# A change to a kernel

A Trainium2 kernel in raw Bass for eight cores. Each change is traced through the code before it is run; then its result is given, and at the end why.

## The inputs

From the reference program:

~~~python
kernel_name = 'mk_seq_postln_d1_jaxref_1024_1b75bf'
~~~

The reference program's inputs, by name, type and shape, before any split over the cores:

~~~text
L0_attn_x: float32 [8, 2048, 1024]
L0_attn_wq_w: float32 [1024, 1024]
L0_attn_wq_b: float32 [1024]
L0_attn_wk_w: float32 [1024, 1024]
L0_attn_wk_b: float32 [1024]
L0_attn_wv_w: float32 [1024, 1024]
L0_attn_wv_b: float32 [1024]
L0_attn_wo_w: float32 [1024, 1024]
L0_attn_wo_b: float32 [1024]
L0_ffn_wqkv: float32 [2, 1024, 1536]
L0_ffn_q_scale: float32 [2, 64]
L0_ffn_k_scale: float32 [2, 64]
L0_ffn_wo: float32 [2, 512, 1024]
L0_ffn_ln_g: float32 [2, 1024]
L0_ffn_ln_b: float32 [2, 1024]
L0_ffn_w1: float32 [2, 1024, 5460]
L0_ffn_b1: float32 [2, 5460]
L0_ffn_w2: float32 [2, 2730, 1024]
L0_ffn_b2: float32 [2, 1024]
~~~

## The kernel

This version passes the check below. Parts that the changes do not touch are left out, as marked.

~~~python
import contextlib
import collections
import itertools
import numpy as np
import ml_dtypes
import concourse.bass as bass
import concourse.mybir as mybir
from concourse.bass_utils import run_bass_kernel_spmd
F32 = mybir.dt.float32
BF16 = mybir.dt.bfloat16
AF = mybir.ActivationFunctionType
ALU = mybir.AluOpType
AX = mybir.AxisListType
BF = ml_dtypes.bfloat16
D = 1024
T = 2048
NT = T // 128
NF = D // 128
NP = 8
HD = 64
GSCALE = HD ** -0.5
LP = 4
WIN = 512
NW = T // WIN
HID = 2730
HIDP = 2816
NHC = HIDP // 128
QK_SCALE = 8.0
GOFF = 60.0
LOFF = 36.0
MASKED = -30000.0
SHUF_SWAP = [i ^ 1 for i in range(32)]
def _pair_perm():
    pp = np.empty(HD, np.int64)
    pp[0::2] = np.arange(32)
    pp[1::2] = np.arange(32) + 32
    return pp
def host_constants():
# ... lines 39 to 48 left out
    c["g_cos"] = np.tile(cos64, (2, 1)).astype(np.float32)
    c["g_sin"] = np.tile(sin64, (2, 1)).astype(np.float32)
# ... lines 51 to 57 left out
    def inter(even, odd):
        out = np.empty((64, T))
        out[0::2] = even; out[1::2] = odd
        return np.tile(out, (2, 1)).astype(np.float32)
# ... lines 62 to 64 left out
    c["xpos"] = np.ascontiguousarray(
        tabs.reshape(4, 128, NW, WIN).transpose(2, 1, 0, 3).reshape(NW, 128, 4 * WIN))
    kk = np.arange(128)[:, None]; qq = np.arange(128)[None, :]
    tri_u = np.where(qq >= kk, 0.0, MASKED).astype(np.float32)
# ... lines 69 to 75 left out
def prep_weights(inp):
# ... lines 77 to 79 left out
    def rows(a, k):
        m = a.shape[1]
        return np.ascontiguousarray(a.reshape(k, 128, m).transpose(1, 0, 2).reshape(128, k * m))
    def spread(v):
        return np.ascontiguousarray(np.broadcast_to(np.asarray(v).reshape(1, -1), (128, np.asarray(v).size)))
# ... lines 85 to 98 left out
    for l in range(2):
# ... lines 100 to 103 left out
        qs = np.tile(np.asarray(inp["L0_ffn_q_scale"][l])[perm], 2)
        ks = np.tile(np.asarray(inp["L0_ffn_k_scale"][l])[perm], 2)
# ... lines 106 to 122 left out
class Step:
    def __init__(self):
        self.tr = self.qk = self.nk = self.mlp = self.w2 = None
        self.av, self.segs, self.done, self.ex = [], [], [], []
MM = {"V": 8, "K": 8, "Q": 8, "s": 1, "W": 8, "X": 8, "v": 8, "k": 8, "q": 8, "o": 4, "h": 8, "Y": 8}
PAIR_JOBS = [("K", 0), ("K", 1), ("K", 2), ("s", 4), ("K", 3), ("s", 5), ("Q", 0), ("s", 6), ("Q", 1), ("s", 7),
             ("Q", 2), ("s", 0), ("Q", 3), ("s", 1), ("s", 2), ("s", 3)]
LAYER_TILES = [[(4, 0, 0, 512)], [(5, 128, 0, 384), (7, 384, 384, 128)], [(6, 256, 0, 256), (1, 0, 256, 256)],
               [(3, 0, 0, 512)], [(2, 0, 0, 384), (0, 0, 384, 128)]]
def layer_units(w):
    if w > 0:
        return LAYER_TILES
    return [LAYER_TILES[0], LAYER_TILES[1], LAYER_TILES[2][:1]]
class Plan:
    def __init__(self):
# ... lines 138 to 150 left out
        self.index = {j: g for g, j in enumerate(self.jobs)}
    def bank(self, job):
        if self.wide:
            self.turn = (self.turn + 1) % 4
            return 4 + self.turn
        return 13 - max(6, self.banks[-1]) if self.banks else 6
    def now(self):
        return len(self.steps)
    def push(self, kind, l, a, b, ready=0):
        self.queue.append((ready, (kind, l, a, b)))
        self.queue.sort(key=lambda j: 0 if j[1][0] in "hX" else 1 if j[1][0] == "o" else 2)
    def step(self, mm=0, qk=None, tr=None, mlp=None, w2=None, nk=None):
        s = Step()
        now = self.now()
        s.tr, s.qk, s.mlp, s.w2, s.nk = tr, qk, mlp, w2, nk
        while mm > 0:
            if self.open is None:
                i = next((i for i, (ready, _) in enumerate(self.queue) if ready <= now), None)
                if i is None or (len(s.done) > 1 and not self.wide):
                    break
                job = self.queue[i][1]
                if job[0] in "KQsV" and qk is not None and self.left.get(self.bank(job), -2) + 1 > now:
                    break
                self.queue.pop(i)
                self.open = [len(self.jobs), 0, MM[job[0]]]
                self.jobs.append(job)
                self.banks.append(self.bank(job))
            g, m0, end = self.open
            m1 = end if self.jobs[g][0] in "hX" or self.wide else min(end, m0 + mm)
            s.segs.append((g, m0, m1))
            mm -= 2 if self.jobs[g][0] in "hX" else m1 - m0
            if m1 == end:
                s.done.append(g)
                self.open = None
            else:
                self.open[1] = m1
        if qk is not None:
            self.pend.append(qk)
        first = qk is not None and self.pend and self.units[self.pend[0]][2] and self.units[self.pend[0]][0] > 0
        while len(self.pend) > (3 if first else 2) or (qk is None and nk is None and self.pend and not s.av):
            s.av.append(self.pend.pop(0))
            first = False
        s.ex = self.later.pop(now, [])
        if self.lns and self.lns[0][0] <= now:
            _, stage, t, kind = self.lns[0]
            l = max(stage - 1, 0)
            if t < 2 or (kind, l, t - 2, 0) in self.ended:
                self.lns.pop(0)
                s.ex.append(("L2", stage, t))
                self.push(kind, l, t, 0, now + (2 if t >= 12 and kind == "h" else 6 if kind == "X" and t < 11 else 3))
        self.steps.append(s)
        for g in s.done:
            self.ended[self.jobs[g]] = now
            self.left[self.banks[g]] = now + (2 if self.jobs[g][0] in "KQ" else 1)
            self.follow(self.jobs[g], now)
        for u in s.av:
            if self.units[u][-1]:
                self.closed(self.units[u][0], now)
        return s
    def mm_left(self):
        return sum(2 if j[0] in "hX" else MM[j[0]] for _, j in self.queue) + (self.open[2] - self.open[1] if self.open else 0)
# ... lines 212 to 226 left out
    def closed(self, n, now):
        kind, l, a, b = self.chunks[n]
        if kind == "g" and a == NP - 1:
            for t in range(4 * b, 4 * b + 4):
                for h in range(2):
                    self.push("W", 0, t, h, now + (8 if b < 3 else 6))
        elif kind == "l" and b == LP - 1 and a < NW - 1:
            for i in range(4):
                for h in range(2):
                    self.push("o", l, 4 * a + i, h, now + 3 + 4 * i)
    def load(self):
        for i in range(NT + 1):
            if i < NT:
                self.step(tr=i)
            if i > 0:
                self.push("V", 0, i - 1, 0)
# ... lines 243 to 248 left out
            while self.queue:
                self.step(8)
        for t in range(4):
            self.push("V", 0, t, 1)
            if t < 2:
                self.push("s", 0, 0, 7 - 4 * t)
        while self.queue:
            self.step(8)
    def attention(self):
        for p in range(NP - 2):
# ... lines 259 to 267 left out
        for p, j in ((7, 0), (7, 1), (6, 2), (7, 2), (6, 3), (7, 3)):
            n = len(self.chunks)
            self.chunks.append(("g", 0, p, j))
            for kt in range(NT):
                u = len(self.units)
                self.units.append((n, kt, kt == 0, kt == NT - 1))
                self.step(3, qk=u)
        while self.pend:
            self.step(8)
    def pairs(self, chunks, steps, most):
        total = self.mm_left()
        given = 0
        for s, ((p, j), kt) in enumerate(itertools.product(chunks, range(NT))):
# ... lines 281 to 285 left out
            want = min(total, -(-total * (s + 1) // steps))
            self.step(min(most, want - given), qk=u)
            given = total - self.mm_left()
        assert self.mm_left() == 0, (chunks, self.mm_left())
    def window_jobs(self, l, w):
        for c in range(LP):
            self.push("k", l, w, c)
            self.push("q", l, w, c)
            if c > 0 and c < 3:
                self.push("v", l, w, 2 * c - 2)
                self.push("v", l, w, 2 * c - 1)
    def norm(self, mm):
        if self.norms and self.norms[0][0] <= self.now():
            _, l, w, c = self.norms.pop(0)
            u = len(self.units)
            self.units.append((None, (l, w, c), False, False))
            self.later[self.now() + 1].append(("F", l, (w, c)))
            self.ended[("n", l, w, c)] = self.now()
            self.step(mm, nk=u)
    def layer(self, l):
        self.begin.append(self.now())
        self.wide = True
        self.window_jobs(l, 0)
        for w in range(NW):
            if w + 1 < NW:
                self.window_jobs(l, w + 1)
            rest = LP * len(layer_units(w))
            for c in range(LP):
                n = len(self.chunks)
                self.chunks.append(("l", l, w, c))
                tiles = layer_units(w)
                for i in range(len(tiles)):
                    while not self.unit_ready(l, w, c):
                        if self.norms and self.norms[0][0] <= self.now():
                            self.norm(8)
                        else:
                            self.step(8)
                    self.wide = False
                    fill = max(4, -(-self.mm_left() // rest))
                    rest -= 1
                    self.norm(fill // 2)
                    u = len(self.units)
                    self.units.append((n, i, i == 0, i == len(tiles) - 1))
                    self.step(fill, qk=u)
        while self.queue or self.open or self.pend:
            self.step(8)
        for t in range(12, 16):
            for h in range(2):
                self.push("o", l, t, h)
        while self.queue or self.open:
            self.step(8)
        first = [(cc, b) for cc in range(3) for b in range(3)]
        for cc, b in first:
            self.step(mlp=(l, cc, b))
            if any(ready <= self.now() for ready, _ in self.queue):
                self.step(8)
        while self.later or self.lns or self.queue:
            self.step(8)
        rest = [(cc, 3) for cc in range(3)] + [(cc, b) for cc in range(3, NHC) for b in range(4)]
        for cc, b in rest:
            self.step(mlp=(l, cc, b))
        for t in range(NT):
            self.step(w2=(l, t))
            if l == 0 and t > 0:
                self.push("Y", l, t - 1, 0)
                self.step(8)
            if l == 1:
                self.later[self.now()].append(("L1", 3, t))
                self.later[self.now()].append(("L2", 3, t))
        if l == 0:
            self.push("Y", l, NT - 1, 0)
            self.step(8)
        while self.later:
            self.step()
    def unit_ready(self, l, w, c):
        need = ("n", l, w, c)
        if self.wide and self.open is not None or ("v", l, w, 3) not in self.ended:
            return False
        return need in self.ended and self.ended[need] + 2 < self.now()
class Sems:
    def __init__(self, nc, es):
        self.nc, self.es = nc, es
    def add(self, *names):
        for n in names:
            self.__setattr__(n, self.es.enter_context(self.nc.semaphore(n)))
class Mem:
    pass
class Count:
    def __init__(self):
        self.n = 0
    def up(self):
        self.n += 1
        return 1
def build_nc():
    nc = bass.Bass("TRN2", target_bir_lowering=False)
    X = nc.dram_tensor("x", [T, D], F32, kind="ExternalInput").ap()
    OUT = nc.dram_tensor("out", [T, D], F32, kind="ExternalOutput").ap()
    dins = {}
    def din(name, shape, dt=F32):
        dins[name] = nc.dram_tensor(name, list(shape), dt, kind="ExternalInput").ap()
    for nm, shp in [("wqk", (NP, 128, NF * 256)), ("wv", (2, 128, NF * 512)), ("wo", (128, NF * D)),
                    ("bqk", (128, 4 * NP)), ("bv", (128, D)), ("bo", (128, D)),
                    ("g_cos", (128, T)), ("g_sin", (128, T)), ("xpos", (NW, 128, 4 * WIN)), ("zrow", (1, 512))]:
        din(nm, shp)
    din("ident", (128, 128), BF16)
# ... lines 391 to 398 left out
    spill_x2 = nc.dram_tensor("spill_x2", [T, D], F32, kind="Internal").ap()
    spill_x3 = nc.dram_tensor("spill_x3", [T, D], F32, kind="Internal").ap()
    spill_x1 = [nc.dram_tensor(f"spill_x1{l}", [T + 1, D], F32, kind="Internal").ap() for l in range(2)]
    plan = Plan()
    JOBS, INDEX, UNITS, CHUNKS, STEPS = plan.jobs, plan.index, plan.units, plan.chunks, plan.steps
    before, last, evicted, nv, ns = [], {}, [], 0, 0
    for g, job in enumerate(JOBS):
# ... lines 406 to 410 left out
        else:
            nv += 1
            evicted.append(("V", nv))
    lchunk = {c[1:]: n for n, c in enumerate(CHUNKS) if c[0] == "l"}
    gchunk = {c[2:]: n for n, c in enumerate(CHUNKS) if c[0] == "g"}
    NU = len(UNITS)
# ... lines 417 to 422 left out
    wide_last = [[max(g for g, j in enumerate(JOBS) if j[1] == l and j[0] in "vkqWX" and plan.banks[g] == b)
                  for b in (4, 5)] for l in range(2)]
    mlp_order = [[st.mlp[1:] for st in STEPS if st.mlp is not None and st.mlp[0] == l] for l in range(2)]
    NM = len(mlp_order[0])
    def mlp_pair(i):
        if i < 9:
            return i % 3, i - 3 if i >= 3 else None
        p = (i - 9) % 4
        if i - 9 >= 4:
            return p, i - 4
        return p, 6 + p if p < 3 else None
    mlp_last = [max(i for i in range(NM) if mlp_pair(i)[0] == p) for p in range(4)]
    chunk_end = [[max(i for i, (cc, b) in enumerate(mlp_order[l]) if cc == c) for c in range(NHC)] for l in range(2)]
    es = contextlib.ExitStack()
    with es:
        KB = 1024
        base = 3
        arena = es.enter_context(nc.sbuf_tensor("ARENA", [128, (207 - base) * KB // 4], F32)).ap()
        s = Sems(nc, es)
        m = Mem()
        def at(kb, elems, dt, p0=0, pn=128):
            size = 4 if dt == F32 else 2
            e0 = int((kb - base) * KB) // size
            return arena.bitcast(dt)[p0:p0 + pn, e0:e0 + elems]
        def small(name, cols, dt=F32):
            return es.enter_context(nc.sbuf_tensor(name, [128, cols], dt)).ap()
# ... lines 449 to 451 left out
        bqk = small("bqk_s", 4 * NP)
        b1c = small("b1_s", 2 * NHC)
        sc = [small(f"sc{i}", 4) for i in range(2)]
        mx = [small(f"mx{i}", 8) for i in range(2)]
# ... lines 456 to 465 left out
        PS = es.enter_context(nc.psum_tensor("PS", [128, 4096], F32)).ap()
        PSB = PS.bitcast(BF16)
        def bank(b, n=1):
            return PS[:, b * 512:(b + n) * 512]
        def bank16(b):
            return PSB[:, b * 1024:(b + 1) * 1024]
        m.XW = [at(3 + 8 * w, 4096, BF16).rearrange("p (c t) -> p c t", c=NF) for w in range(NW)]
        m.V = [[at(35 + 6 * p, 16 * 192, BF16)[:, i * 192:(i + 1) * 192] for i in range(NT)] for p in range(NP)]
        m.Vall = at(35, NP * NT * 192, BF16).rearrange("p (b c) -> p b c", c=192)
# ... lines 475 to 498 left out
        m.LNT = at(67, D, F32)
        m.kT = [[at(71 + 4 * w + c, 512, BF16) for c in range(LP)] for w in range(3)]
        m.vT = [[at(k, 768, BF16) for k in w] for w in ((83, 84.5, 87, 88.5), (91, 92.5, 95, 96.5), (99, 100.5, 109, 113))]
        m.oT = [[at(k, 512, BF16) for k in w] for w in ((86, 90, 94, 98), (102, 105, 106, 203))]
        m.TR = [at(k, 512, F32) for k in (103, 107, 111, 123)]
        m.qT = [[at(115 + 4 * w + c, 512, BF16) for c in range(LP)] for w in range(2)]
        m.LB = at(125, D, F32)
        m.TAB = [at(k, 4 * 512, F32) for k in (59, 131, 139, 131)]
# ... lines 507 to 511 left out
        m.W1 = [at(35 + 4 * i, NF * 256, BF16) for i in range(4)]
        m.H2 = [[at(51 + 22 * b + c, 512, BF16) for c in range(NHC)] for b in range(NW)]
        m.W2 = at(139, NHC * D, BF16)
        m.XM = [at(183 + 4 * i, D, F32) for i in range(3)]
        m.B2 = at(195, D, F32)
        m.GL = [at(199 + 2 * i, 512, F32) for i in range(3)]
        m.XB2 = [at(199 + 2 * i, D, BF16) for i in range(2)]
        m.X2R = [at(35 + 4 * i, D, F32) for i in range(4)]
        s.add("D_id", "D_c", "D_cs", "D_bv", "D_x0", "D_x1", "D_x2", "D_x3", "D_qk0", "D_qk1", "D_wv0", "D_wv1", "D_wo", "D_bo",
# ... lines 521 to 524 left out
              "S_xt", "S_exp", "S_pj", "S_sq", "S_ri", "S_rc", "S_rs", "S_gg", "S_own", "S_gel", "S_xb",
              "V_cst", "V_xc", "V_pj", "V_ra", "V_rb", "V_ta", "V_kq", "V_oe", "V_rs", "V_rc", "V_ot", "V_own", "V_g", "V_mv", "V_ln",
              "V_x0", "V_lb", "V_h2", "V_w2",
              "P_one", "P_kq", "P_sq", "P_ot", "P_xr", "P_xb", "P_tab", "P_ab", "P_own", "P_lone")
# ... lines 529 to 540 left out
        def exps(u):
            kind, l, a, b = CHUNKS[UNITS[u][0]]
            if valued[u] % 4 < 3:
                return m.P[valued[u] % 4]
            return P4[2 if kind == "l" else int(a >= 4)]
        def job_done(e, *job):
            e.wait_ge(s.T_pj, INDEX[job] + 1)
        def job_evicted(e, g):
            eng, n = evicted[g]
            if eng == "V":
                e.wait_ge(s.V_pj, n)
            else:
                e.wait_ge(s.S_pj, n)
        rope = {j: r for r, j in enumerate(j for j in JOBS if j[0] in "KQ")}
        rope_job = {r: j for j, r in rope.items()}
        def rope_index(p, idx):
            return rope[("Q", 0, p, idx) if idx < 4 else ("K", 0, p, idx - 4)]
        def lrope(l, w, r):
            return 32 * l + 8 * w + r
        def tab_ready(e, l, w):
            e.wait_ge(D_tab[w], 16 * ((2 * l + 1 + (w == 3)) if w % 2 else l + 1))
        def sums_used(e, n):
            if n < 32:
                e.wait_ge(s.P_ot, n + 1)
            else:
                e.wait_ge(s.V_ot, n - 31)
        def ln_index(stage, t):
            return 16 * stage + t
        def after_w2(e, l):
            e.wait_ge(s.T_w2, 16 * (l + 1))
        def sync_program(e):
# ... lines 572 to 592 left out
            e.dma_start(out=m.TAB[0], in_=dins["xpos"][0]).then_inc(s.D_tab0, 16)
            job_done(e, "Q", 0, NP - 1, 3)
            e.dma_start(out=m.BO, in_=dins["bo"]).then_inc(s.D_bo, 16)
            e.wait_ge(s.V_rb, 64)
# ... lines 597 to 611 left out
        def sync_layer(e, l):
            if l == 0:
                job_done(e, "W", 0, 15, 1)
                e.wait_ge(s.P_xr, 16)
            else:
# ... lines 617 to 624 left out
            e.dma_start(out=m.LB, in_=dins[f"l{l}_lb"]).then_inc(s.D_lc, 16)
            e.dma_start(out=b1c, in_=dins[f"l{l}_b1"]).then_inc(s.D_lc, 16)
            e.wait_ge(s.P_xb, 16)
            src = spill_x2 if l == 0 else spill_x3
            k0 = 4 + 4 * l
            for t in range(4):
# ... lines 631 to 633 left out
                e.dma_start(out=m.XR[t], in_=src[t * 128:(t + 1) * 128, :]).then_inc(D_xr[t], 16)
            for w in range(NW):
                if w == 1:
                    e.wait_ge(s.P_ab, lrope(l, 1, 7) + 1)
# ... lines 638 to 676 left out
        def gpsimd_program(e):
# ... lines 678 to 686 left out
            for now, st in enumerate(STEPS):
# ... lines 688 to 696 left out
                if st.qk is not None:
# ... lines 698 to 701 left out
                    if kind == "g" and a == NP - 1 and b == 0 and i == 6:
                        for t in range(4):
                            e.wait_ge(s.D_bo, 16)
                            e.wait_ge(D_xr[t], 16)
                            e.tensor_tensor(m.XR[t], m.XR[t], m.BO, ALU.add).then_inc(s.P_xr, xr.up())
                    if kind == "l" and b == 0 and i == 0 and a < NW - 1 and (l, a + 1) not in folded:
                        folded.append((l, a + 1))
                        gpsimd_fold(e, l, a + 1)
                for g in st.done:
                    kind, l, a, b = JOBS[g]
                    if kind in "KQ":
# ... lines 713 to 717 left out
                        if r >= 4:
                            k0, _, p0, c0 = rope_job[r - 4]
                            job_done(e, "s", 0, p0, c0 + (4 if k0 == "K" else 0))
                        e.wait_ge(s.P_kq, r + 1)
                        e.tensor_tensor(m.SQ[r % 4], dst, dst, ALU.mult).then_inc(s.P_sq, sq.up())
# ... lines 723 to 739 left out
                    elif kind == "W" and b == 1 and a == 15:
                        job_done(e, "W", 0, 15, 1)
                        for w in (1, 2):
                            gpsimd_ones(e, w)
                    if kind == "q" and a == NW - 1 and b == LP - 1:
                        for cc in range(4):
                            e.wait_ge(s.T_pj, g + 1)
                            e.dma_start(out=m.W1[cc], in_=dins[f"l{l}_w1"][cc]).then_inc(D_w1[cc], 16)
                for n in (UNITS[u][0] for u in st.av if UNITS[u][3] and CHUNKS[UNITS[u][0]][0] == "g"):
                    wait = 6 if n < 31 else 1
# ... lines 750 to 764 left out
                for what, stage, t in st.ex:
                    if what == "L2" and stage == 0:
                        e.wait_ge(s.V_ln, ln_index(0, t) + 1)
                        if t >= 2:
                            job_done(e, "X", 0, t - 2, 0)
                        e.tensor_copy(m.XB[t % 2], m.XR[t % 4]).then_inc(s.P_xb, xb.up())
                        if t + 4 < NT:
                            added.setdefault(now + 3, []).append(t + 4)
                for t in added.pop(now, []):
                    e.wait_ge(D_xr[t % 4], 16 * (t // 4 + 1))
                    e.tensor_tensor(m.XR[t % 4], m.XR[t % 4], m.BO, ALU.add).then_inc(s.P_xr, xr.up())
                if st.mlp is not None:
                    l, cc, b = st.mlp
                    i = mtile[l]
                    mtile[l] += 1
                    if i >= 9 and b == 3 and i == chunk_end[l][cc] and w1_next[l] < NHC:
                        nx = w1_next[l]
                        w1_next[l] += 1
                        e.wait_ge(s.T_g, NM * l + chunk_end[l][nx - 4] + 1)
                        e.dma_start(out=m.W1[nx % 4], in_=dins[f"l{l}_w1"][nx]).then_inc(D_w1[nx % 4], 16)
                    if i >= 9 and i - 9 < NHC:
                        k = i - 9
                        job_done(e, "h", l, 15, 0)
                        e.wait_ge(s.P_ab, 32 * (l + 1))
                        e.dma_start(out=m.W2[:, k * D:(k + 1) * D], in_=dins[f"l{l}_w2"][:, k * D:(k + 1) * D]).then_inc(s.D_w2, 16)
# ... lines 790 to 809 left out
        def gpsimd_weights(e, p):
            if p + 2 < NP:
                job_done(e, "Q", 0, p, 3)
                e.dma_start(out=m.WQK[p % 2], in_=dins["wqk"][p + 2]).then_inc(D_qk[p % 2], 16)
            if p == 3:
                job_done(e, "V", 0, 15, 1)
                e.dma_start(out=m.WO, in_=dins["wo"]).then_inc(s.D_wo, 16)
            if p == 4:
                e.wait_ge(s.T_av, 256)
                e.dma_start(out=m.LQK, in_=dins["l0_wqk"]).then_inc(s.D_lw, 16)
                e.dma_start(out=m.LV, in_=dins["l0_wv"]).then_inc(s.D_lw, 16)
        def gpsimd_layer(e, l):
            if l == 1:
                after_w2(e, 0)
            gpsimd_fold(e, l, 0)
            for w in range(1 if l == 0 else 3):
                gpsimd_ones(e, w)
        def gpsimd_ones(e, w):
            for i in range(4):
                e.memset(m.vT[w][i].rearrange("p (q c) -> p q c", q=4)[:, :, 64:128], 1.0).then_inc(s.P_lone, 1)
        def gpsimd_fold(e, l, w):
            e.wait_ge(s.D_sc, 64)
            tab_ready(e, l, w)
            for k in (3, 1):
                tab = m.TAB[w][:, k * 512:(k + 1) * 512]
                e.tensor_scalar(tab, tab, sc[l][:, k:k + 1], None, ALU.mult).then_inc(s.P_tab, 1)
        def tensor_program(e):
            mtile = [0, 0]
            e.wait_ge(s.D_id, 16)
            for st in STEPS:
# ... lines 840 to 853 left out
                for u in st.av:
                    tensor_values(e, u)
                if st.mlp is not None:
                    l, cc, b = st.mlp
                    i = mtile[l]
                    mtile[l] += 1
                    tensor_hidden(e, l, i, cc, b)
                if st.w2 is not None:
                    tensor_output(e, *st.w2)
        def tensor_scores(e, u):
            n, i, first, final = UNITS[u]
            kind, l, a, b = CHUNKS[n]
            S = bank(2 * (u % 2), 2)
# ... lines 867 to 892 left out
        def masked(w, i):
            if i == 0 or (i == 2 and w == 0):
                return [(0, 0, 128)]
            if i in (1, 2):
                return [(0, 0, 128), (384, 0 if i == 1 else 256, 128)]
            return [(384, 256, 128)] if i == 3 else [(256, 256, 256)]
        def tensor_sums(e, u):
            l, w, c = UNITS[u][1]
            S = bank(2 * (u % 2), 2)
            r = lrope(l, w, 2 * c)
            e.wait_ge(s.S_exp, u - 1)
            if u in layer_u0 and l == 1:
                e.wait_ge(s.V_w2, 16)
            e.wait_ge(s.S_sq, r + 2)
            e.matmul(S[:, 0:512], ones2, m.SQL[r % 4], start=True, stop=True)
            e.matmul(S[:, 512:1024], ones2, m.SQL[r % 4 + 1], start=True, stop=True).then_inc(s.T_qk, 1)
        def tensor_values(e, u):
            n, i, first, final = UNITS[u]
            kind, l, a, b = CHUNKS[n]
            P = exps(u)
            if first:
                e.wait_ge(s.V_oe, n)
                if kind == "l" and a == 0 and b == 0:
                    for g in wide_last[l]:
                        job_evicted(e, g)
            if kind == "g":
                if first and b == 0:
                    g = INDEX[("V", 0, NT - 1, a // 4)]
                    job_evicted(e, g)
                    e.wait_ge(s.P_one, 1)
                e.wait_ge(s.S_exp, u + 1)
                for h in range(2):
                    k = e.matmul(bank(4 + h), m.V[a][i][:, 64 * h:64 * h + 128], P[:, h * 512:(h + 1) * 512],
                                 start=first, stop=final)
                k.then_inc(s.T_av, 1)
            else:
                if first and b == 0:
                    job_evicted(e, INDEX[("v", l, a, 3)])
                    e.wait_ge(s.P_lone, 12 * l + 4 * min(a + 1, 3))
                e.wait_ge(s.S_exp, u + 1)
                tiles = layer_units(a)[i]
                for j, (kt, q0, col, width) in enumerate(tiles):
                    v = m.vT[(a if kt >= 4 else a - 1) % 3][kt % 4]
                    for h in range(2):
                        k = e.matmul(bank(4 + h)[:, q0:q0 + width], v[:, b * 192 + 64 * h:b * 192 + 64 * h + 128],
                                     P[:, h * 512 + col:h * 512 + col + width], start=first and j == 0,
                                     stop=final and j == len(tiles) - 1)
                k.then_inc(s.T_av, 1)
        def tensor_job(e, g, m0, m1):
            kind, l, a, b = JOBS[g]
            out = bank(plan.banks[g])
            out16 = bank16(plan.banks[g])
            if m0 == 0:
                if before[g] is not None:
                    job_evicted(e, before[g])
                if plan.banks[g] < 6:
                    if l == 0:
                        e.wait_ge(s.V_oe, 32)
                    else:
                        e.wait_ge(s.V_w2, 16)
# ... lines 953 to 977 left out
                for c in range(m0, m1):
                    k = e.matmul(out, m.OT[c][:, a * 128:(a + 1) * 128], m.WO[:, c * D + b * 512:c * D + (b + 1) * 512],
                                 start=c == 0, stop=c == 7)
            elif kind in "XhY":
                if m0 == 0:
                    if kind == "X":
                        e.wait_ge(s.P_xb, a + 1)
                    elif kind == "h":
                        e.wait_ge(s.V_ln, ln_index(l + 1, a) + 1)
                    else:
                        e.wait_ge(s.S_xb, a + 1)
                        if a < 2:
                            e.wait_ge(s.V_h2, NM)
                            e.wait_ge(s.S_gel, NM)
                src = {"X": m.XB, "h": m.HB, "Y": m.XB2}[kind][a % 2]
                for c in range(m0, m1):
                    k = e.transpose(out16[:, c * 128:(c + 1) * 128], src[:, c * 128:(c + 1) * 128], ident)
            elif kind in "vkq":
                if m0 == 0:
                    job_evicted(e, INDEX[("X" if l == 0 else "Y", 0, 4 * a + 3, 0)])
                    e.wait_ge(s.V_x0, l + 1)
                    e.wait_ge(s.D_lw, 32 * (l + 1))
                for c in range(m0, m1):
                    if kind == "v":
                        k = e.matmul(out, m.XW[a][:, c, b * 128:(b + 1) * 128], m.LV[:, c * 512:(c + 1) * 512],
                                     start=c == 0, stop=c == 7)
                    else:
                        col = c * D + b * 128 + (512 if kind == "k" else 0)
                        k = e.matmul(out, m.LQK[:, col:col + 128], m.XW[a][:, c, :], start=c == 0, stop=c == 7)
            elif kind == "o":
                if m0 == 0:
                    sums_used(e, lchunk[(l, a // 4, LP - 1)])
                    e.wait_ge(s.D_lo, 16 * (l + 1))
                for c in range(m0, m1):
                    k = e.matmul(out, m.oT[(a // 4) % 2][c][:, (a % 4) * 128:(a % 4 + 1) * 128],
                                 m.LO[:, c * D + b * 512:c * D + (b + 1) * 512], start=c == 0, stop=c == 3)
            if m1 == MM[kind]:
                k.then_inc(s.T_pj, 1)
        def tensor_hidden(e, l, i, cc, b):
            p, prev = mlp_pair(i)
            if i < 3:
                e.wait_ge(s.S_exp, layer_u1[l])
                e.wait_ge(s.V_oe, lchunk[(l, NW - 1, LP - 1)] + 1)
            if i == 12:
                job_evicted(e, INDEX[("h", l, 14, 0)])
                job_evicted(e, INDEX[("h", l, 15, 0)])
            if b == 0 or i < 9 or cc < 3:
                e.wait_ge(D_w1[cc % 4], 16 * ((6 if cc % 4 < 2 else 5) * l + cc // 4 + 1))
            if i < 3:
                job_evicted(e, INDEX[("h", l, 4 * b + 3, 0)])
            if b == 3 and cc < 3:
                job_evicted(e, INDEX[("h", l, 15, 0)])
            for ag in range(2):
                if prev is not None and ag == 0:
                    e.wait_ge(s.V_h2, NM * l + prev + 1)
                elif prev is not None:
                    e.wait_ge(s.S_gel, NM * l + prev + 1)
                for c in range(NF):
                    k = e.matmul(bank(2 * p + ag), m.W1[cc % 4][:, c * 256 + ag * 128:c * 256 + ag * 128 + 128],
                                 m.XW[b][:, c, :], start=c == 0, stop=c == 7)
                k.then_inc(s.T_a if ag == 0 else s.T_g, 1)
        def tensor_output(e, l, t):
            if t == 0:
                e.wait_ge(s.D_w2, 16 * NHC * (l + 1))
                e.wait_ge(s.V_h2, NM * (l + 1))
            if t < 3:
                e.wait_ge(s.S_gel, NM * l + mlp_last[t] + 1)
                e.wait_ge(s.V_h2, NM * l + mlp_last[t] + 1)
            else:
                e.wait_ge(s.V_w2, 16 * l + t - 2)
            for cc in range(NHC):
                for h in range(2):
                    k = e.matmul(bank(2 * (t % 3) + h), m.H2[t // 4][cc][:, (t % 4) * 128:(t % 4 + 1) * 128],
                                 m.W2[:, cc * D + h * 512:cc * D + (h + 1) * 512], start=cc == 0, stop=cc == NHC - 1)
            k.then_inc(s.T_w2, 1)
        def vector_program(e):
            own = Count()
            guard = Count()
            mtile = [0, 0]
            sums, recips, outs = {}, {}, {}
            e.memset(tiny, 1e-30).then_inc(s.V_cst, 1)
            e.memset(eps, 1e-5).then_inc(s.V_cst, 1)
            for now, st in enumerate(STEPS):
                for i in ((0, 1, 2) if st.tr == 0 else () if st.tr is None or st.tr + 2 >= NT else (st.tr + 2,)):
                    e.wait_ge(D_x[i % 4], 16 * (i // 4 + 1))
# ... lines 1063 to 1065 left out
                for n in outs.pop(now, []):
                    kind, l, a, b = CHUNKS[n]
                    if a >= 2:
                        job_done(e, "o", l, 4 * a - 5, 1)
                    e.wait_ge(s.S_rc, n - 31)
                    e.tensor_tensor(m.oT[a % 2][b][0:64, :], m.RA[n % 2][0:64, :], m.R[n % 2][0:64, :], ALU.mult)
                    e.tensor_tensor(m.oT[a % 2][b][64:128, :], m.RB[n % 2][64:128, :], m.R[n % 2][64:128, :],
                                    ALU.mult).then_inc(s.V_ot, 1)
                for u in (u for u in st.av if UNITS[u][3]):
                    n = UNITS[u][0]
                    e.wait_ge(s.T_av, valued[u] + 1)
                    if n >= 2:
                        sums_used(e, n - 2)
                    e.tensor_copy(m.RAB[n % 2], bank(4, 2)).then_inc(s.V_oe, 1)
                    if CHUNKS[n][0] == "l":
                        outs.setdefault(now + (1 if CHUNKS[n][2:] == (NW - 1, LP - 1) else 2), []).append(n)
                if st.qk == 0:
                    for l in range(2):
# ... lines 1084 to 1090 left out
                        for k in range(4):
                            recips.setdefault(now + (0 if last else 2 + k), []).append((n, k))
                for n in sums.pop(now, []):
                    p = n % 2
                    e.wait_ge(s.V_oe, n + 1)
                    e.tensor_copy(m.R[p][0:64, :], m.RA[p][64:128, :]).then_inc(s.V_rs, 1)
                    e.tensor_copy(m.R[p][64:128, :], m.RB[p][0:64, :]).then_inc(s.V_rs, 1)
                for n, k in recips.pop(now, []):
                    r = m.R[n % 2][:, k * 128:(k + 1) * 128]
                    e.wait_ge(s.V_rs, 2 * (n + 1))
                    e.reciprocal(r, r).then_inc(s.V_rc, 1)
                for what, a, b in st.ex:
                    if what == "G1":
                        p = b
                        x = mx[p % 2]
                        e.wait_ge(s.V_pj, evicted[INDEX[("s", 0, p, 3)]][1])
                        e.reduce_max(mk, x[:, 4:8], axis=AX.X).then_inc(s.V_g, guard.up())
                        e.wait_ge(s.V_g, guard.n)
                        e.tensor_scalar(gprod, x[:, 0:4], mk, None, ALU.mult).then_inc(s.V_g, guard.up())
                        e.wait_ge(s.V_g, guard.n)
                        e.tensor_copy(gsw[0:64, :], gprod[64:128, :]).then_inc(s.V_g, guard.up())
                        e.tensor_copy(gsw[64:128, :], gprod[0:64, :]).then_inc(s.V_g, guard.up())
                        e.wait_ge(s.V_g, guard.n)
                        e.tensor_tensor(gc, gprod, gsw, ALU.max).then_inc(s.V_g, guard.up())
                    elif what == "G2":
                        e.wait_ge(s.S_gg, 2 * (b + 1))
                        e.tensor_scalar(gbias[b % 2], gc, -1.01 * GSCALE, GOFF, ALU.mult, ALU.add).then_inc(s.V_g, guard.up())
                    elif what == "F":
                        vector_final(e, a, *b)
                    elif what == "L1":
                        vector_mean(e, a, b, own)
                    elif what == "L2":
                        vector_norm(e, a, b, own)
                if st.mlp is not None:
                    l, cc, b = st.mlp
                    i = mtile[l]
                    mtile[l] += 1
                    j = NM * l + i
                    if i == 0:
                        e.wait_ge(s.D_lc, 48 * (l + 1))
                    e.wait_ge(s.S_gel, j + 1)
                    e.wait_ge(s.T_a, j + 1)
                    if i == 0:
                        job_done(e, "h", l, 11, 0)
                    e.scalar_tensor_tensor(m.H2[b][cc], bank(2 * mlp_pair(i)[0]), b1c[:, cc:cc + 1], m.GL[j % 3],
                                           ALU.add, ALU.mult).then_inc(s.V_h2, 1)
                if st.w2 is not None:
                    l, t = st.w2
                    e.wait_ge(s.T_w2, 16 * l + t + 1)
                    e.wait_ge(s.P_xr, 16 + 16 * l + t + 1)
                    e.tensor_tensor(m.XM[t % 3], bank(2 * (t % 3), 2), m.XM[t % 3], ALU.add).then_inc(s.V_w2, 1)
                    if l == 1:
                        e.wait_ge(s.V_w2, 16 + t + 1)
                        for h in range(2):
                            e.bn_stats(stats[t % 4][:, 6 * h:6 * h + 6], m.XM[t % 3][:, h * 512:(h + 1) * 512]).then_inc(s.V_own, own.up())
                    if l == 0 and t == NT - 1:
                        vector_layer(e, 1)
        def vector_layer(e, l):
            if l == 0:
                job_done(e, "Q", 0, NP - 1, 3)
            else:
                e.wait_ge(s.T_g, NM)
            e.memset(m.XW[0][:, 4:8, 0:1], 0.0).then_inc(s.V_x0, 1)
        def vector_bound(e, l, own):
            e.wait_ge(s.D_sc, 64)
            for k in range(2):
                e.reduce_max(lm[:, k:k + 1], m.SR[l][:, 64 * k:64 * k + 64], axis=AX.X,
                             apply_absolute_value=True).then_inc(s.V_own, own.up())
            e.wait_ge(s.V_own, own.n)
            e.tensor_tensor(lbias[l], lm[:, 0:1], lm[:, 1:2], ALU.mult).then_inc(s.V_own, own.up())
            e.wait_ge(s.V_own, own.n)
            e.tensor_scalar(lbias[l], lbias[l], -1.02 * QK_SCALE, LOFF, ALU.mult, ALU.add).then_inc(s.V_lb, 1)
        def vector_mean(e, stage, t, own):
            k = ln_index(stage, t)
            st = stats[t % 4]
            if stage in (1, 2):
                e.wait_ge(D_sh[t % 4], 16 * (4 * (stage - 1) + t // 4 + 1))
                e.bn_stats(st[:, 6:12], m.XR[t % 4][:, 512:1024]).then_inc(s.V_own, own.up())
            e.wait_ge(s.V_own, own.n)
            if k >= 4:
                e.wait_ge(s.V_ln, k - 3)
            e.bn_aggr(mv[t % 4], st).then_inc(s.V_mv, 1)
        def vector_norm(e, stage, t, own):
            k = ln_index(stage, t)
            e.wait_ge(s.S_rs, k + 1)
            if stage in (0, 3):
                z = m.XR[t % 4] if stage == 0 else m.XM[t % 3]
# ... lines 1178 to 1186 left out
            if t >= 2:
                job_done(e, "h", l, t - 2, 0)
            e.scalar_tensor_tensor(m.HB[t % 2], m.LNT, rstd[t % 4], m.LB, ALU.mult, ALU.add).then_inc(s.V_ln, 1)
        def vector_job(e, g, own):
            kind, l, a, b = JOBS[g]
            src = bank(plan.banks[g])
            src16 = bank16(plan.banks[g])
            if kind in "hY":
# ... lines 1195 to 1239 left out
            elif kind == "X":
# ... lines 1241 to 1247 left out
                else:
                    if w < NW - 1:
                        e.tensor_copy(m.XW[w + 1][:, 4:8, 0:1], t3[:, 4:8, 127:128])
                    e.tensor_copy(m.XW[w][:, 4:8, i * 128 + 1:(i + 1) * 128], t3[:, 4:8, 0:127]).then_inc(s.V_pj, 1)
            elif kind == "v":
                if a == 3:
                    e.wait_ge(s.T_av, valued[units_of[lchunk[(l, 2, 0)]]])
                k = e.tensor_copy(m.vT[a % 3][b].rearrange("p (q h c) -> p q h c", q=4, c=64)[:, :, 0::2, :],
                                  src.rearrange("p (q h c) -> p q h c", q=4, h=2))
# ... lines 1257 to 1264 left out
        def vector_final(e, l, w, c):
            e.wait_ge(s.S_ri, sums_of.index(sum_unit[(l, w, c)]) + 1)
            for i, dst in enumerate((m.kT[w % 3][c], m.qT[w % 2][c])):
                r = lrope(l, w, 2 * c + i)
                e.wait_ge(s.P_ab, r + 1)
                e.scalar_tensor_tensor(dst, m.RI[:, 512 * i:512 * i + 512], 1e12, m.TR[r % 4], ALU.min, ALU.mult).then_inc(s.V_kq, 1)
        def scalar_program(e):
# ... lines 1272 to 1276 left out
            for st in STEPS:
# ... lines 1278 to 1282 left out
                if st.qk is not None:
                    u = st.qk
                    n, i, first, final = UNITS[u]
                    kind, l, a, b = CHUNKS[n]
                    if u >= 4:
# ... lines 1288 to 1293 left out
                    if kind == "g":
                        if first:
                            e.wait_ge(s.V_g, 6 * (a + 1))
                        e.wait_ge(s.T_qk, u + 1)
                        e.activation(exps(u), bank(2 * (u % 2), 2), AF.Exp, bias=gbias[a % 2][:, b:b + 1],
                                     scale=GSCALE).then_inc(s.S_exp, 1)
                    else:
                        if first:
                            e.wait_ge(s.V_lb, 2)
                            if l == 1 and a == 0 and b == 0:
# ... lines 1304 to 1307 left out
                        e.activation(exps(u).rearrange("p (h t) -> p h t", h=2)[:, :, 0:width],
                                     bank(2 * (u % 2), 2).rearrange("p (h t) -> p h t", h=2)[:, :, 0:width],
                                     AF.Exp, bias=lbias[l]).then_inc(s.S_exp, 1)
                if st.nk is not None:
# ... lines 1312 to 1317 left out
                    if r == 32:
                        job_done(e, "Y", 0, NT - 1, 0)
                    e.wait_ge(s.T_qk, u + 1)
                    e.activation(m.RI, bank(2 * (u % 2), 2), AF.Ln, bias=tiny).then_inc(s.S_exp, 1)
                    e.wait_ge(s.S_exp, u + 1)
                    e.activation(m.RI, m.RI, AF.Exp, scale=-0.5).then_inc(s.S_ri, 1)
                for what, l, job in st.ex:
                    if what == "SQ":
                        r = lrope(l, job[2], 2 * job[3] + (job[0] == "q"))
                        if r >= 4:
                            k = r - 4
                            e.wait_ge(s.T_qk, sum_unit[(k // 32, k % 32 // 8, k % 8 // 2)] + 1)
                        job_evicted(e, INDEX[job])
                        e.activation(m.SQL[r % 4], m.TB[r % 2], AF.Square).then_inc(s.S_sq, 1)
                for g in st.done:
                    scalar_job(e, g, own)
                for n in closed:
                    p = n % 2
                    e.wait_ge(s.V_oe, n + 1)
                    sums_used(e, n - 2)
                    e.activation(m.R[p][0:64, :], m.RA[p][64:128, :], AF.Ln).then_inc(s.S_own, own.up())
                    e.activation(m.R[p][64:128, :], m.RB[p][0:64, :], AF.Ln).then_inc(s.S_own, own.up())
                    e.wait_ge(s.S_own, own.n)
                    e.activation(m.R[p], m.R[p], AF.Exp, scale=-1.0).then_inc(s.S_rc, 1)
                closed = [UNITS[u][0] for u in st.av if UNITS[u][3] and CHUNKS[UNITS[u][0]][0] == "l"]
                for what, a, b in st.ex:
                    if what == "G1":
                        e.wait_ge(s.V_g, 6 * b + 5)
                        e.activation(gc, gc, AF.Ln, bias=tiny).then_inc(s.S_gg, gg.up())
                        e.wait_ge(s.S_gg, gg.n)
                        e.activation(gc, gc, AF.Exp, scale=0.5).then_inc(s.S_gg, gg.up())
                    elif what == "L1":
                        k = ln_index(a, b)
                        e.wait_ge(s.V_mv, k + 1)
                        e.activation(rstd[b % 4], mv[b % 4][:, 1:2], AF.Ln, bias=eps).then_inc(s.S_own, own.up())
                        e.wait_ge(s.S_own, own.n)
                        e.activation(rstd[b % 4], rstd[b % 4], AF.Exp, scale=-0.5).then_inc(s.S_rs, 1)
                if st.mlp is not None:
                    l, cc, b = st.mlp
                    i = mtile[l]
                    mtile[l] += 1
                    j = NM * l + i
                    if i == 0:
                        e.wait_ge(s.D_lc, 48 * (l + 1))
                        e.wait_ge(s.V_kq, 32 * (l + 1))
                    e.wait_ge(s.T_g, j + 1)
                    if j >= 3:
                        e.wait_ge(s.V_h2, j - 2)
                    e.activation(m.GL[j % 3], bank(2 * mlp_pair(i)[0] + 1), AF.Gelu,
                                 bias=b1c[:, NHC + cc:NHC + cc + 1]).then_inc(s.S_gel, 1)
                if st.w2 is not None and st.w2[0] == 0:
                    l, t = st.w2
                    e.wait_ge(s.V_w2, t + 1)
                    if t < 2:
                        e.wait_ge(s.V_h2, NM)
                    else:
                        job_done(e, "Y", 0, t - 2, 0)
                    e.copy(m.XB2[t % 2], m.XM[t % 3]).then_inc(s.S_xb, 1)
        def scalar_job(e, g, own):
            kind, l, a, b = JOBS[g]
            src = bank(plan.banks[g])
            src16 = bank16(plan.banks[g])
            if kind not in "hY":
                return
            e.wait_ge(s.T_pj, g + 1)
            if kind == "h":
                w, i = divmod(a, 4)
                e.copy(m.XW[w][:, :, i * 128:(i + 1) * 128], src16.rearrange("p (c t) -> p c t", c=NF)).then_inc(s.S_pj, 1)
            else:
                w, i = divmod(a, 4)
                t3 = src16.rearrange("p (c t) -> p c t", c=NF)
                e.copy(m.XW[w][:, 0:4, i * 128:(i + 1) * 128], t3[:, 0:4, :])
                if i < 3:
                    e.copy(m.XW[w][:, 4:8, i * 128 + 1:(i + 1) * 128 + 1], t3[:, 4:8, :]).then_inc(s.S_pj, 1)
                else:
                    if w < NW - 1:
                        e.copy(m.XW[w + 1][:, 4:8, 0:1], t3[:, 4:8, 127:128])
                    e.copy(m.XW[w][:, 4:8, i * 128 + 1:(i + 1) * 128], t3[:, 4:8, 0:127]).then_inc(s.S_pj, 1)
        block = es.enter_context(nc.Block())
        block.sync(sync_program)
        block.gpsimd(gpsimd_program)
        block.tensor(tensor_program)
        block.vector(vector_program)
        block.scalar(scalar_program)
    return nc
def kernel(**inputs):
    consts = host_constants()
    w = prep_weights(inputs)
    nc = build_nc()
    x = np.asarray(inputs["L0_attn_x"])
    in_maps = []
# ... lines 1409 to 1417 left out
~~~

## The check

Each version is built for the chip and then run in the instruction-level simulator with its race detector on. The run must end, and the outputs must be finite and agree with the reference within bounds. A version can fail by a data race, a semaphore race, a deadlock, NaN or inf, wrong values, a read of memory that it has not written, or a refusal by the build. The simulator fills memory that was never written with NaN and refuses most reads of bytes that still belong to an earlier tile.

## Change 1, to the kernel above

~~~diff
--- before.py
+++ after.py
@@ -329,13 +329,15 @@
                     self.step(fill, qk=u)
         while self.queue or self.open or self.pend:
             self.step(8)
+        first = [(cc, b) for cc in range(3) for b in range(3)]
+        for cc, b in first[:2]:
+            self.step(mlp=(l, cc, b))
         for t in range(12, 16):
             for h in range(2):
                 self.push("o", l, t, h)
         while self.queue or self.open:
             self.step(8)
-        first = [(cc, b) for cc in range(3) for b in range(3)]
-        for cc, b in first:
+        for cc, b in first[2:]:
             self.step(mlp=(l, cc, b))
             if any(ready <= self.now() for ready, _ in self.queue):
                 self.step(8)
@@ -1017,7 +1019,8 @@
             p, prev = mlp_pair(i)
             if i < 3:
                 e.wait_ge(s.S_exp, layer_u1[l])
-                e.wait_ge(s.V_oe, lchunk[(l, NW - 1, LP - 1)] + 1)
+                if p == 2:
+                    e.wait_ge(s.V_oe, lchunk[(l, NW - 1, LP - 1)] + 1)
             if i == 12:
                 job_evicted(e, INDEX[("h", l, 14, 0)])
                 job_evicted(e, INDEX[("h", l, 15, 0)])
@@ -1130,8 +1133,6 @@
                         e.wait_ge(s.D_lc, 48 * (l + 1))
                     e.wait_ge(s.S_gel, j + 1)
                     e.wait_ge(s.T_a, j + 1)
-                    if i == 0:
-                        job_done(e, "h", l, 11, 0)
                     e.scalar_tensor_tensor(m.H2[b][cc], bank(2 * mlp_pair(i)[0]), b1c[:, cc:cc + 1], m.GL[j % 3],
                                            ALU.add, ALU.mult).then_inc(s.V_h2, 1)
                 if st.w2 is not None:
~~~

### Trace

1. Hunks, in order.
 - `layer`: tiles `first[:2]`, (0,0) and (0,1), become steps ahead of the `o` pushes for t=12..15; `first[2:]` stays behind them. Touched: banks 0-3, `GL`, `H2[0][0]`, `H2[1][0]`, `S_gel`, `T_a`, `T_g`, `V_h2`.
 - `tensor_hidden`: the `V_oe` wait for i<3 now holds only for p == 2.
 - `vector_program`: `job_done(e, "h", l, 11, 0)` at i == 0 is gone.

2. Does removing `V_oe` for p=0,1 expose PSUM? `mlp_pair(0)`=(0,None), `mlp_pair(1)`=(1,None), so tiles 0 and 1 write banks 0,1 and 2,3. `V_oe` counts `tensor_copy(m.RAB[n % 2], bank(4, 2))`, banks 4 and 5, first used by tile 2 (p=2), which keeps the wait. Banks 0-3 were read by the Exp and Ln activations, which raise `S_exp`, and `e.wait_ge(s.S_exp, layer_u1[l])` stays. The definition of `layer_u1` is left out; its wait is unchanged.

3. Can the early tiles stall? Tile 0 waits for eviction of h 3 and tile 1 of h 7. `closed` pushes window 1's `o` jobs at `now + 3 + 4 * i` once that window closes, with two more windows to run, so h 7 has ample steps; `follow` is left out, so the exact step is not computed. Tile 2 still waits for h 11 and still comes after the `o` drain. No cycle shows in the printed lines.

4. Does the dropped `job_done` matter for `H2`? `H2[0][0]` is 51-52 KB and `H2[1][0]` is 73-74 KB, the latter inside `kT[0][2]` (71+2), used by window 3 as 3%3=0. The vector write waits `T_a >= j+1`. The Trainium skill's TensorE page says matmuls complete in program order, so the score matmuls reading that kT have finished. Owners of 51 KB are partly left out; no fault is claimed there.

5. What other storage do the early tiles write? The GELU writes `m.GL[j % 3]`, with `m.GL = [at(199 + 2 * i, 512, F32) ...]`: 512 fp32 is 2048 bytes, so the slots are 199-201, 201-203, 203-205 KB. `m.oT` second set is `(102, 105, 106, 203)`, each 512 bf16 = 1024 bytes, so `oT[1][3]` is 203-204 KB. It overlaps `GL[2]`. Window 3 uses `oT[3 % 2] = oT[1]`, exactly what `o` for t=12..15 reads.

6. Which slots do the early tiles take? NHC = 2816/128 = 22. NM = 9 + 3 + 19*4 = 88. Layer 0: j=0,1, so `GL[0]`, `GL[1]`; 199-203 KB does not touch 203. A first glance would close the question here, but j = NM*l + i. Layer 1: j=88 gives 88%3=1, `GL[1]`; j=89 gives 89%3=2, `GL[2]`, at 203-205 KB. So layer 1's tile 1 writes over `oT[1][3]` before the `o` jobs that need it.

7. Is that write ordered against the readers? Scalar's GELU for j=89 waits `T_g >= 90` and `V_h2 >= 87`. TensorE issues tile 1, then the `o` jobs, whose printed waits are `sums_used` (`V_ot`), `D_lo`, and, where present, the previous user's eviction of its bank. None of the first two conditions concerns `S_gel`. The first `o` jobs (12,0) and (12,1) use banks last held by older jobs, so their eviction waits do not cover the GELU. With c=3 they read `m.oT[1][3]` while ScalarE may write the same bytes: nothing orders the pair. Later `o` jobs may be held by vector evictions placed after tile 1's product, but then they read GELU bytes instead of attention output.

8. And the writer of `oT[1][3]`? The final chunk's `outs` run on VectorE one step after its values, behind `S_rc`, and raise `V_ot`. The GELU does not wait on `V_ot`; `V_h2 >= 87` predates it. So write against write is unordered too. In the old order the `o` jobs precede tile 1 on TensorE, and `T_g` orders the GELU behind them; moving the tile removes that closure.

9. Remaining pieces: `D_lc` and `V_kq` waits at scalar i == 0 remain, and `V_kq` rises in `vector_final` well earlier. Semaphore totals do not change and operand shapes are the same, so build legality is unaffected.

10. Ranking: the overlap of `GL[2]` with `oT[1][3]` in layer 1 is met first, as an unordered ScalarE write against TensorE reads and a VectorE write. Wrong values would follow from it, but the race detector should meet the pair first. A data race is forecast.

Verdict before the run: it fails with a data race (chance of passing: 5 in 100).

### Result

The version produced NaN or inf.

~~~text
NonfiniteError: ARENA has 23 nan elements, 0.140380859375%
~~~

## Trying a fix

Steps 5 to 7 found it. The 23 NaN of 0.140380859375% make 16384 elements, one 128 by 128 slice of `ARENA`: likely `oT[1][3]` read as bf16 over fp32 GELU bytes of j=89. Counting slots by `i` keeps both early tiles off `GL[2]`.

~~~diff
--- before.py
+++ after.py
@@ -1134,5 +1134,5 @@
                     e.wait_ge(s.S_gel, j + 1)
                     e.wait_ge(s.T_a, j + 1)
-                    e.scalar_tensor_tensor(m.H2[b][cc], bank(2 * mlp_pair(i)[0]), b1c[:, cc:cc + 1], m.GL[j % 3],
+                    e.scalar_tensor_tensor(m.H2[b][cc], bank(2 * mlp_pair(i)[0]), b1c[:, cc:cc + 1], m.GL[i % 3],
                                            ALU.add, ALU.mult).then_inc(s.V_h2, 1)
                 if st.w2 is not None:
@@ -1365,5 +1365,5 @@
                     if j >= 3:
                         e.wait_ge(s.V_h2, j - 2)
-                    e.activation(m.GL[j % 3], bank(2 * mlp_pair(i)[0] + 1), AF.Gelu,
+                    e.activation(m.GL[i % 3], bank(2 * mlp_pair(i)[0] + 1), AF.Gelu,
                                  bias=b1c[:, NHC + cc:NHC + cc + 1]).then_inc(s.S_gel, 1)
                 if st.w2 is not None and st.w2[0] == 0:
~~~

Layer 1 now starts at `GL[0]` and `GL[1]`, 199 to 203 KB; tile 2 takes `GL[2]` behind the `o` jobs. Within a layer, `V_h2` at j - 2 still frees each slot. At the boundary i=87 and the next i=0 share `GL[0]`, but ScalarE has already waited for `V_h2` at `NM` before `XB2`. The remaining risk is a left-out owner of the early `H2` bytes, exposed by the dropped `job_done`. A pass is likely. Chance of passing: 82 in 100.

The patched version passed the check.

The run confirms that counting slots by `i` in both lines removes the NaN; it was not run on a chip. The patch cures the fault, and both early tiles stay early. It gives up nothing printed. Moving `oT[1][3]` off 203 KB would be another place, if free space exists, which the left-out lines hide. The run does not prove the slice that the try calls likely, nor the dropped `job_done` alone, since no run tested that hunk by itself.

## Why change 1 failed

A buffer shared by address is safe only while every reader of its old content comes before the new write in that layer's slot rotation. The rotation runs on `j`, and NM = 88 is not a multiple of 3, so layer 1 starts one slot further than layer 0. Before the change every `o` matmul preceded tile 0 on TensorE, and the GELU's `T_g` wait put it behind them, whatever the slot.

A chip would be harmed: the bytes are overwritten before they are read.

The trace in hindsight. The cause was found in steps 5 to 7; the class was wrong. Step 10 says "the race detector should meet the pair first", but the NaN was reported first. Step 7's reading of `sums_used` (`V_ot`) holds: VectorE issues the last chunk's `outs` ahead of both early tiles' products, so that count does not order the GELU before the read. Of the first two `o` jobs step 7 says that the eviction waits "do not cover the GELU", without computing banks, and the printed lines show no chain that does. For the later `o` jobs it names the chain, through the vector evictions after tile 1's product, so they can read NaN without any race.

Step 7 had already stated the other outcome, "they read GELU bytes instead of attention output". The printed dtypes, `GL` as F32 and `oT` as BF16 over one address, showed that such a read can decode as NaN; step 10 went on to "wrong values" and never considered it. Step 8's unordered write pair is not confirmed by the message. The patched version's pass fits the overlap as the fault, since it changes only the slot choice and adds no wait.

To carry over. When a step is moved ahead of the last readers of an aliased buffer, compute its rotating slot in every layer, and check whether the overwritten bytes are read under a narrower float dtype, where NaN can come before any race report.
